# Filler matmuls on the PE at the start of the kernel and in the first image's schedule, written to a PSUM corner of ring slot 3

A Trainium2 kernel in raw Bass, reviewed for correctness before it was run.

## The reference

~~~python
import numpy as np
import jax
import jax.numpy as jnp
def _softmax(x, axis=-1):
    return jax.nn.softmax(x, axis=axis)
def _gelu(x):
    return jax.nn.gelu(x, approximate=True)
def _silu(x):
    return jax.nn.silu(x)
def _sigmoid(x):
    return jax.nn.sigmoid(x)
def _layernorm(x, axis=-1, eps=1e-05):
    m = jnp.mean(x, axis=axis, keepdims=True)
    v = jnp.var(x, axis=axis, keepdims=True)
    return (x - m) / jnp.sqrt(v + eps)
def _scatter_add(tgt, idx, src, axis=0):
    return tgt.at[idx].add(src)
def _segment_sum(src, seg, n):
    return jax.ops.segment_sum(src, seg, n)
kernel_name = 'mk_conv_seq_d2_conv_nchw512_r2_33354e'
def setup_inputs(seed: int=0):
    np.random.seed(seed)
    _w = jnp.asarray
    def _rec_inputs():
        import jax
        import jax.numpy as jnp
        _gk = jax.random.key(seed)
        x = -0.0003929 + 0.9999 * jax.random.normal(jax.random.fold_in(_gk, 1), (8, 256, 32, 32), jnp.float32)
        return x
    x = _rec_inputs()
    def _L0_conv_setup():
        import jax, jax.numpy as jnp
        import numpy as np
        key = jax.random.key(seed)
        ks = jax.random.split(key, 8)
        B, C, H, W = (8, 256, 32, 32)
        Cq = C // 8
        x = jax.random.normal(ks[0], (B, C, H, W), dtype=jnp.float32)
        s = 1.0 / np.sqrt(C)
        Wq = jax.random.uniform(ks[1], (Cq, C), jnp.float32, -s, s)
        bq = jax.random.uniform(ks[2], (Cq,), jnp.float32, -s, s)
        Wk = jax.random.uniform(ks[3], (Cq, C), jnp.float32, -s, s)
        bk = jax.random.uniform(ks[4], (Cq,), jnp.float32, -s, s)
        Wv = jax.random.uniform(ks[5], (C, C), jnp.float32, -s, s)
        bv = jax.random.uniform(ks[6], (C,), jnp.float32, -s, s)
        gamma = jnp.float32(0.1) * jnp.ones((1,), jnp.float32)
        return {'x': x, 'Wq': Wq, 'bq': bq, 'Wk': Wk, 'bk': bk, 'Wv': Wv, 'bv': bv, 'gamma': gamma}
    _L0_conv_all = _L0_conv_setup()
    _L0_conv_in = {k: v for k, v in _L0_conv_all.items() if k in ('Wq', 'bq', 'Wk', 'bk', 'Wv', 'bv', 'gamma')}
    del _L0_conv_all
    def _L1_conv_setup():
        import jax, jax.numpy as jnp
        import numpy as np
        import math
        GROUPS = 32
        EPS = 1e-05
        def _group_norm(x, w, b):
            B, C, H, W = x.shape
            xr = x.reshape(B, GROUPS, C // GROUPS, H, W)
            mean = xr.mean(axis=(2, 3, 4), keepdims=True)
            var = xr.var(axis=(2, 3, 4), keepdims=True)
            xn = ((xr - mean) * jax.lax.rsqrt(var + EPS)).reshape(B, C, H, W)
            return xn * w[None, :, None, None] + b[None, :, None, None]
        key = jax.random.key(seed)
        ks = jax.random.split(key, 6)
        C = 256
        B, H, W = (4, 32, 32)
        s = 1.0 / math.sqrt(C)
        return {'x': jax.random.normal(ks[0], (B, C, H, W), dtype=jnp.float32), 'norm_w': jnp.ones((C,), jnp.float32), 'norm_b': jnp.zeros((C,), jnp.float32), 'q_w': jax.random.normal(ks[1], (C, C), jnp.float32) * s, 'q_b': jnp.zeros((C,), jnp.float32), 'k_w': jax.random.normal(ks[2], (C, C), jnp.float32) * s, 'k_b': jnp.zeros((C,), jnp.float32), 'v_w': jax.random.normal(ks[3], (C, C), jnp.float32) * s, 'v_b': jnp.zeros((C,), jnp.float32), 'proj_w': jax.random.normal(ks[4], (C, C), jnp.float32) * s, 'proj_b': jnp.zeros((C,), jnp.float32)}
    _L1_conv_all = _L1_conv_setup()
    _L1_conv_in = {k: v for k, v in _L1_conv_all.items() if k in ('norm_w', 'norm_b', 'q_w', 'q_b', 'k_w', 'k_b', 'v_w', 'v_b', 'proj_w', 'proj_b')}
    del _L1_conv_all
    return {'x': x, 'L0_conv_Wq': _L0_conv_in['Wq'], 'L0_conv_bq': _L0_conv_in['bq'], 'L0_conv_Wk': _L0_conv_in['Wk'], 'L0_conv_bk': _L0_conv_in['bk'], 'L0_conv_Wv': _L0_conv_in['Wv'], 'L0_conv_bv': _L0_conv_in['bv'], 'L0_conv_gamma': _L0_conv_in['gamma'], 'L1_conv_norm_w': _L1_conv_in['norm_w'], 'L1_conv_norm_b': _L1_conv_in['norm_b'], 'L1_conv_q_w': _L1_conv_in['q_w'], 'L1_conv_q_b': _L1_conv_in['q_b'], 'L1_conv_k_w': _L1_conv_in['k_w'], 'L1_conv_k_b': _L1_conv_in['k_b'], 'L1_conv_v_w': _L1_conv_in['v_w'], 'L1_conv_v_b': _L1_conv_in['v_b'], 'L1_conv_proj_w': _L1_conv_in['proj_w'], 'L1_conv_proj_b': _L1_conv_in['proj_b']}
def reference(x, L0_conv_Wq, L0_conv_bq, L0_conv_Wk, L0_conv_bk, L0_conv_Wv, L0_conv_bv, L0_conv_gamma, L1_conv_norm_w, L1_conv_norm_b, L1_conv_q_w, L1_conv_q_b, L1_conv_k_w, L1_conv_k_b, L1_conv_v_w, L1_conv_v_b, L1_conv_proj_w, L1_conv_proj_b):
    import jax
    import jax.numpy as jnp
    def _L0_conv_ref(x, Wq, bq, Wk, bk, Wv, bv, gamma):
        import jax, jax.numpy as jnp
        import numpy as np
        B, C, H, W = x.shape
        N = H * W
        xf = x.reshape(B, C, N)
        q = jnp.einsum('oc,bcn->bno', Wq, xf) + bq
        k = jnp.einsum('oc,bcn->bon', Wk, xf) + bk[None, :, None]
        v = jnp.einsum('oc,bcn->bon', Wv, xf) + bv[None, :, None]
        energy = jnp.einsum('bnc,bcm->bnm', q, k)
        attn = jax.nn.softmax(energy, axis=-1)
        out = jnp.einsum('bcj,bij->bci', v, attn).reshape(B, C, H, W)
        return gamma[0] * out + x
    def _L1_conv_ref(x, norm_w, norm_b, q_w, q_b, k_w, k_b, v_w, v_b, proj_w, proj_b):
        import jax, jax.numpy as jnp
        import numpy as np
        import math
        GROUPS = 32
        EPS = 1e-05
        def _group_norm(x, w, b):
            B, C, H, W = x.shape
            xr = x.reshape(B, GROUPS, C // GROUPS, H, W)
            mean = xr.mean(axis=(2, 3, 4), keepdims=True)
            var = xr.var(axis=(2, 3, 4), keepdims=True)
            xn = ((xr - mean) * jax.lax.rsqrt(var + EPS)).reshape(B, C, H, W)
            return xn * w[None, :, None, None] + b[None, :, None, None]
        B, C, H, W = x.shape
        HW = H * W
        h_ = _group_norm(x, norm_w, norm_b).reshape(B, C, HW)
        q = jnp.einsum('oc,bcn->bon', q_w, h_) + q_b[None, :, None]
        k = jnp.einsum('oc,bcn->bon', k_w, h_) + k_b[None, :, None]
        v = jnp.einsum('oc,bcn->bon', v_w, h_) + v_b[None, :, None]
        scale = 1.0 / math.sqrt(C)
        attn = jnp.einsum('bct,bcs->bts', q, k) * scale
        attn = jax.nn.softmax(attn, axis=-1)
        out = jnp.einsum('bcs,bst->bct', v, attn)
        out = jnp.einsum('oc,bcn->bon', proj_w, out) + proj_b[None, :, None]
        return x + out.reshape(B, C, H, W)
    def _gn(v, G=32, eps=1e-05):
        B_, C_, H_, W_ = v.shape
        g = v.reshape(B_, G, C_ // G, H_, W_)
        m = jnp.mean(g, axis=(2, 3, 4), keepdims=True)
        s = jnp.var(g, axis=(2, 3, 4), keepdims=True)
        return ((g - m) / jnp.sqrt(s + eps)).reshape(v.shape)
    def _ln_c(v, eps=1e-06):
        m = jnp.mean(v, axis=1, keepdims=True)
        s = jnp.var(v, axis=1, keepdims=True)
        return (v - m) / jnp.sqrt(s + eps)
    def _ln_t(v, eps=1e-05):
        m = jnp.mean(v, axis=-1, keepdims=True)
        s = jnp.var(v, axis=-1, keepdims=True)
        return (v - m) / jnp.sqrt(s + eps)
    def _to_tokens(v):
        B_, C_, H_, W_ = v.shape
        return v.reshape(B_, C_, H_ * W_).transpose(0, 2, 1)
    def _from_tokens(t, like):
        B_, C_, H_, W_ = like.shape
        return t.transpose(0, 2, 1).reshape(B_, C_, H_, W_)
    x = _L0_conv_ref(x, L0_conv_Wq, L0_conv_bq, L0_conv_Wk, L0_conv_bk, L0_conv_Wv, L0_conv_bv, L0_conv_gamma)
    x = _L1_conv_ref(x, L1_conv_norm_w, L1_conv_norm_b, L1_conv_q_w, L1_conv_q_b, L1_conv_k_w, L1_conv_k_b, L1_conv_v_w, L1_conv_v_b, L1_conv_proj_w, L1_conv_proj_b)
    return x
_drawn_inputs = setup_inputs
def setup_inputs(seed=0):
    import zlib
    import numpy as np
    out = dict(_drawn_inputs(seed))
    spreads = {'L1_conv_norm_w': (1.0, 0.2),
     'L1_conv_norm_b': (0.0, 0.1),
     'L1_conv_q_b': (0.0, 0.429),
     'L1_conv_k_b': (0.0, 0.8),
     'L1_conv_v_b': (0.0, 0.1),
     'L1_conv_proj_b': (0.0, 0.1)}
    factors = {'L0_conv_Wq': 5.179,
     'L0_conv_bq': 8.0,
     'L0_conv_Wk': 5.073,
     'L0_conv_bk': 8.0,
     'L0_conv_Wv': 5.037,
     'L0_conv_bv': 8.0}
    for name, (base, spread) in spreads.items():
        noise = np.random.default_rng([zlib.crc32(name.encode()), seed]).standard_normal(out[name].shape)
        drawn = base * np.exp(spread * noise) if base else spread * noise
        out[name] = jnp.asarray(drawn.astype(out[name].dtype))
    for name, factor in factors.items():
        out[name] = (out[name] * factor).astype(out[name].dtype)
    return out
~~~

## The kernel before

This version passed the check below.

Parts that the change does not touch are left out, as marked.

~~~python
from contextlib import ExitStack
import concourse.bass as bass
from concourse import mybir
from concourse.alu_op_type import AluOpType as ALU
F32 = mybir.dt.float32
F32R = mybir.dt.float32r
ACT = mybir.ActivationFunctionType
AX_X = mybir.AxisListType.X
IMAGES, C, N = 8, 256, 1024
P = 128
CT = C // P
TILES = N // P
HALF = 512
HALVES = N // HALF
GROUP = 8
EPS = 1e-5
QK = 32
VW = C + 2
PROBS = 3
PT = 4
BANKS = CT * HALVES
class Step:
    def __init__(self, tile=None, values=None, banks_first=2, slots=(0, 1)):
        self.tile, self.values, self.banks_first, self.slots = tile, values, banks_first, slots
        self.early, self.sides, self.late = [], [], []
        self.early_log = self.log = self.shifts = self.hidden = self.hidden_lo = self.split_x = self.split_x_lo = None
        self.statistics = self.evacuate = self.evacuate_at_once = None
        self.take_weights = self.opening = self.rest = False
    def entries(self):
        return [self.tile] * bool(self.tile) + self.early + self.sides + self.late
PLACE = {("qk", 1, 0): 2, ("value0", 0, 2): 3, ("value0", 0, 3): 0, ("value0", 1, 0): 0, ("value0", 1, 1): 0}
PLACE.update({("weights", 0, m): 3 for m in range(4)})
PLACE.update({("value1", IMAGES - 1, m): m for m in (2, 3)})
PLACE.update({("value1", 0, 0): 2, ("value1", 0, 1): 3, ("value1", 0, 2): 2, ("scores", 2, 5): 3,
              ("value1", 0, 3): 2})
HOST = {("qk", 1, 1): ("qk", 1, 0), ("bias", 0, 0): ("value0", 0, 2),
        ("norm", 0, 0): ("qk", 2, 1), ("norm", 0, 1): ("value0", 2, 0)}
HOST.update({("norm", i, m): ("value0", i + 1, 2 + m) for i in range(1, IMAGES - 1) for m in range(2)})
GUEST = {host: guest for guest, host in HOST.items()}
H_LO_HALVES = (0, IMAGES - 1)
def tiles(kind, image, ks):
    return [(kind, image, k) for k in ks]
def first_image():
    start, scores, opening = Step(slots=(0, 1, 2, 3)), Step(slots=(0, 1, 2)), Step()
    start.sides = tiles("qk", 0, (0, 1)) + tiles("value0", 0, (0, 1))
    scores.late = tiles("scores", 0, (0, 1, 2))
    for m in range(4):
        scores.late += tiles("weights", 0, (m,)) + tiles("scores", 0, (3 + m,))
    scores.late += tiles("scores", 0, (7,))
    scores.take_weights = True
    opening.opening = True
    opening.sides = tiles("qk", 1, (0, 1)) + tiles("value0", 0, (2,))
    opening.late = tiles("shift", 0, (0,))
    steps = [Step(("keys", 0, k), (0, 0, k - 2) if k >= 2 else None) for k in range(TILES)]
    steps[0].sides = tiles("bias", 0, (0,))
    steps[0].rest = True
    for k in range(7):
        steps[k + 1].late = tiles("scores", 1, (k,))
    steps[3].sides = tiles("value0", 0, (3,))
    steps[4].sides = tiles("value0", 1, (0,))
    steps[6].sides = tiles("value0", 1, (1,))
    steps[6].split_x = steps[7].split_x_lo = 2
    s8, s9, s10 = Step(None, (0, 0, 6)), Step(None, (0, 0, 7)), Step(("keys", 1, 1))
    s8.early = tiles("scores", 1, (7,))
    s8.early_log = 1
    s8.late = tiles("value0", 1, (2,))
    s9.sides = tiles("shift", 1, (0,))
    s9.late = tiles("keys", 1, (0,)) + tiles("value0", 1, (3,))
    return [start, scores, opening] + steps + [s8, s9, s10]
def second_image():
    steps = [Step(("keys", 1, k), (0, 1, k - 2), 1) for k in range(2, TILES)]
    steps += [Step(None, (0, 1, 6)), Step(None, (0, 1, 7)), Step()]
    s2, s3, s4, s5, s6, s7, e8, e9, e10 = steps
    s4.statistics = 0
    s4.sides = tiles("qk", 2, (0,))
    s5.sides = tiles("qk", 2, (1,)) + tiles("norm", 0, (0,))
    s6.early = tiles("scores", 2, (0,))
    s6.sides = tiles("value0", 2, (0,)) + tiles("norm", 0, (1,))
    s7.hidden = s7.hidden_lo = 0
    s7.early = tiles("scores", 2, (1,))
    s7.sides = tiles("value0", 2, (1,))
    e8.banks_first = 4
    e8.sides = tiles("query", 0, (0,))
    e8.late = tiles("scores", 2, (2,))
    e9.banks_first = 4
    e9.sides = tiles("query", 0, (1,))
    e9.late = tiles("scores", 2, (3,))
    e10.sides = tiles("value1", 0, (0,)) + tiles("scores", 2, (4,)) + tiles("value1", 0, (1,))
    ones = [Step(("logits", 0, k), (1, 0, k - 2) if k >= 2 else None) for k in range(TILES)]
    ones[0].late = tiles("value1", 0, (2,)) + tiles("scores", 2, (5,))
    ones[1].late = tiles("value1", 0, (3,))
    ones[2].statistics = 1
    ones[3].late = tiles("scores", 2, (6,))
    ones[4].sides = tiles("value0", 2, (2,)) + tiles("norm", 1, (0,))
    ones[4].late = tiles("scores", 2, (7,))
    ones[4].log = ones[5].shifts = 2
    ones[5].sides = tiles("value0", 2, (3,)) + tiles("norm", 1, (1,))
    ones[6].sides = tiles("shift", 2, (0,))
    ones[5].split_x = ones[6].split_x_lo = 3
    return steps + ones
def turn(i):
    steps = [Step() for _ in range(2 * TILES)]
    has = lambda image: 0 <= image < IMAGES
    for s, step in enumerate(steps):
        if s < TILES and has(i):
            step.tile = ("keys", i, s)
        if s >= TILES and has(i - 1):
            step.tile = ("logits", i - 1, s - TILES)
        back = (s - 2) % (2 * TILES)
        layer, image = back // TILES, i - back // TILES - (s < 2)
        if has(image):
            step.values = (layer, image, back % TILES)
        if s < TILES:
            step.banks_first = 1
    if has(i + 1):
        steps[0].late = tiles("qk", i + 1, (0,))
        steps[3].banks_first = 0
        steps[3].sides = tiles("qk", i + 1, (1,))
        for k, s in enumerate((4, 5, 6, 7)):
            steps[s].early = tiles("scores", i + 1, (k,))
        for k, s in enumerate((8, 9, 11, 12)):
            steps[s].late = tiles("scores", i + 1, (4 + k,))
        for m, s in enumerate((9, 11, 12, 13)):
            steps[s].sides = tiles("value0", i + 1, (m,))
        steps[12].log = steps[13].shifts = i + 1
        steps[14].sides = tiles("shift", i + 1, (0,))
    if has(i - 1):
        for m, s in enumerate((4, 5)):
            steps[s].sides = tiles("query", i - 1, (m,))
        for m, s in enumerate((6, 7, 8)):
            steps[s].sides = tiles("value1", i - 1, (m,))
        steps[14].late = tiles("value1", i - 1, (3,))
        steps[1].hidden = steps[2].hidden_lo = i - 1
    if i == IMAGES:
        steps[0].hidden, steps[1].hidden = i - 1, None
        steps[0].hidden_lo, steps[2].hidden_lo = i - 1, None
        steps[8].sides, steps[14].late = [], []
        for m, s in ((2, 8), (3, 9)):
            steps[s].late = tiles("value1", i - 1, (m,))
    if has(i):
        steps[11].statistics = i
        for m, s in enumerate((12, 13)):
            steps[s].sides += tiles("norm", i, (m,))
    if has(i + 2):
        steps[13].split_x, steps[14].split_x_lo = i + 2, i + 2
    return steps
STEPS = first_image() + second_image() + [step for i in range(2, IMAGES + 2) for step in turn(i)]
RING_NO, SLOT, BEFORE, TILE_NO, PHASE_NO = {}, {}, {}, {}, {}
_given, _last = {slot: -1 for slot in range(4)}, {}
for _n, _step in enumerate(STEPS):
    for _entry in _step.entries():
        RING_NO[_entry] = len(RING_NO)
        if _entry in HOST:
            SLOT[_entry], BEFORE[_entry] = SLOT[HOST[_entry]], None
            continue
        _slot = PLACE.get(_entry, min(_step.slots, key=_given.get))
        SLOT[_entry], BEFORE[_entry] = _slot, _last.get(_slot)
        _given[_slot], _last[_slot] = RING_NO[_entry], _entry
        if _entry[0] in ("keys", "logits"):
            TILE_NO[_entry] = len(TILE_NO)
    if _step.values:
        _layer, _image, _k = _step.values
        if _k == 0:
            PHASE_NO[_layer, _image] = len(PHASE_NO)
            for _slot in (2, 3):
                BEFORE[_layer, _image, _slot] = _last.get(_slot)
                _last[_slot] = ("phase", PHASE_NO[_layer, _image], _slot)
        if _k == TILES - 1:
            if _layer == 0 and _image >= 2:
                STEPS[_n + 1].evacuate = (_layer, _image)
            else:
                _step.evacuate_at_once = (_layer, _image)
TILE_OF = list(TILE_NO)
def reader(entry):
    kind, image, m = entry
    return {
        "scores": ("scores_exp", image * TILES + m + 1),
        "keys": ("keys_exp", image * TILES + m + 1),
        "logits": ("logits_exp", image * TILES + m + 1),
        "qk": ("qk_split", image * 2 + m + 1),
        "value0": ("value0_split", image * 4 + m - 1) if image or m >= 2 else ("value0_taken", m + 1),
        "query": ("query_split", image * 2 + m + 1),
        "value1": ("v1_full", image * 4 + m + 1),
        "shift": ("shift_read", image + 1),
        "norm": ("norm_read", image * 2 + m + 1),
        "weights": ("weights_read", 2),
        "phase": ("pv_read", image * BANKS + 2 * (m - 1)),
        "bias": ("bias_read", 1),
    }[kind]
def values_done(tile):
    kind, image, k = tile
    phase = PHASE_NO[int(kind == "logits"), image]
    if k == TILES - 1:
        return "pv_ready", phase * BANKS + BANKS
    return "tile_done", phase * (TILES - 1) + k + 1
SEMAPHORES = (
    "ring_ready", "scores_max", "scores_exp", "log_ready", "shift_ready", "shift_read",
    "keys_exp", "logits_max", "logits_exp", "inv_ready", "p_hi", "p_split", "tile_done",
    "pv_ready", "pv_read", "qk_hi", "qk_split", "value0_taken", "value0_first", "value0_hi", "value0_split", "query_hi", "query_split",
    "v1_full", "v1_hi", "value1_split", "stats_ready", "norm_read", "coef_ready", "h_full", "h_hi", "h_split",
    "x_hi", "x_split", "res0_ready", "res1_ready", "weights_read", "weights_split", "rows_ready", "bias_read",
    "layer0_split", "v0_weights", "small_ready", "ones_ready", "key_hi", "link", "pool_link",
    "wqk_loaded", "wv0_loaded", "weights_loaded", "x_loaded0", "x_loaded1", "x0_loaded", "y_stored")
def build(nc, x, wqk_t, bqk, bk0, wv0_t, bv0, gamma, norm_w, norm_b, wq, bq, wk, bk, wv, bv, wp_t, bp,
          ident, group, y):
    with ExitStack() as ctx:
        def sb(name, shape, dt=F32):
            return ctx.enter_context(nc.sbuf_tensor(name, shape, dt))
        def pair(name, shape):
            return sb(name + "_hi", shape, F32R), sb(name + "_lo", shape, F32R)
        x_in = [sb(f"x_in{j}", [P, CT, N]) for j in range(2)]
        x_hi, x_lo = pair("x", [P, CT, N])
# ... lines 213 to 264 left out
        bv_rows, bq_rows = sb("bv_rows", [P, CT, P]), sb("bq_rows", [P, CT, P])
        ones = sb("ones", [P, P])
        ident_s, group_s = sb("ident_s", [P, P]), sb("group_s", [P, P])
        ident_r = sb("ident_r", [P, P], F32R)
        ring = ctx.enter_context(nc.psum_tensor("ring", [P, 4, N], F32))
        pv_ps = ring[:, 2:4].rearrange("p s (h n) -> p (s h) n", h=2)
        def weight_places(slot):
            return [ring[:, slot, j * HALF:(j + 1) * HALF].rearrange("p (t c) -> p t c", t=CT) for j in range(2)]
        def bias_places(slot):
            out = ring[:, slot, HALF:N]
            return out[:, 0:VW], out[:, VW:VW + CT], out[:, VW + CT:VW + 2 * CT]
        def half_place(entry):
            first = HALF * (entry in HOST)
            return ring[:, SLOT[entry], first:first + HALF]
        def x_split(i):
            return (h_hi, h_lo) if i == 1 else (x_hi, x_lo)
        S = {name: ctx.enter_context(nc.semaphore(name)) for name in SEMAPHORES}
# ... lines 282 to 321 left out
        def _(pool):
            G = nc.gpsimd
# ... lines 324 to 390 left out
            def bias_rows():
                pool.wait_ge(S["weights_loaded"], 16 * 11)
                for rows, b in ((bv_rows, bv_s), (bq_rows, bq_s)):
                    for ct in range(CT):
                        G.tensor_scalar(rows[:, ct], ones[:], b[:, ct:ct + 1], None,
                                        ALU.mult).then_inc(S["rows_ready"], 1)
            def split_weights():
                pool.wait_ge(S["weights_read"], 2)
                for hi, lo, src in ((wqq_hi[:], wqq_lo[:], wqq_f), (wpv_hi[:, :, 0:C], wpv_lo[:, :, 0:C], wpv_f)):
                    link(G.tensor_copy(hi, src))
                    G.tensor_tensor(lo, src, hi.bitcast(F32), ALU.subtract).then_inc(S["weights_split"], 1)
            G.memset(ones[:], 1.0).then_inc(S["ones_ready"], 1)
            G.memset(neg_half[:], -0.5).then_inc(S["ones_ready"], 1)
            G.memset(unit[:], 1.0).then_inc(S["ones_ready"], 1)
            pool.wait_ge(S["ones_ready"], 3)
            small_things()
            first_values0()
# ... lines 408 to 426 left out
        def _(pe):
            mm = nc.tensor.matmul
            def wait(name, n):
                pe.wait_ge(S[name], n)
            def wait_read(entry):
                for got in (entry, GUEST[entry]) if entry in GUEST else (entry,):
                    wait(*reader(got))
                    if got[0] == "qk":
                        wait("key_hi", 2 * got[1] + got[2] + 1)
            def three(out, w_hi, w_lo, m_hi, m_lo, first, last):
                mm(out, w_hi, m_hi, start=first, stop=False)
                mm(out, w_hi, m_lo, start=False, stop=False)
                return mm(out, w_lo, m_hi, start=False, stop=last)
            def scores(i, k, out):
                if k == 0:
                    wait("qk_split", 2 * i + 2)
                    wait("key_hi", 2 * i + 2)
                rows = slice(k * P, (k + 1) * P)
                for cols in half_cols:
                    last = mm(out[:, cols], q4[i % 2][0:96, rows], k4[i % 2][0:96, cols], start=True, stop=True)
                return last
            def keys(i, k, out):
                if i < 2 and k == 0:
                    wait("small_ready", 3)
                if k == 0:
                    wait("shift_read", i + 1)
                rows = slice(k * P, (k + 1) * P)
                for cols in half_cols:
                    last = mm(out[:, cols], k4[i % 2][0:98, rows], q4[i % 2][0:98, cols], start=True, stop=True)
                return last
            def logits(i, k, out):
                if k == 0:
                    wait("query_split", 2 * i + 2)
                rows = slice(k * P, (k + 1) * P)
                for cols in half_cols:
                    for ct in range(CT):
                        last = three(out[:, cols], query_hi[:, ct, rows], query_lo[:, ct, rows],
                                     h_hi[:, ct, cols], h_lo[:, ct, cols], ct == 0, ct == CT - 1)
                return last
            def move_shift(i, out):
                if i == 0:
                    wait("small_ready", 3)
                wait("shift_ready", i + 1)
                for k in range(TILES):
                    last = mm(out[0:2, k * P:(k + 1) * P], shift_pair[:, k], ident_r[:], start=True, stop=True)
                return last
            def project_qk(i, m, out):
                if i == 0 and m == 0:
                    wait("layer0_split", 1)
                wait("x_split", 2 * i + m + 1)
                hi, lo = x_split(i)
                for ct in range(CT):
                    last = three(out, wqk_hi[:, ct], wqk_lo[:, ct], hi[:, ct, half_cols[m]],
                                 lo[:, ct, half_cols[m]], ct == 0, ct == CT - 1)
                return last
            def project_value0(i, m, out):
                if i == 0 and m == 0:
                    wait("v0_weights", 1)
                hi, lo = x_split(i)
                for j in range(2):
                    for ct in range(CT):
                        w = (slice(None), ct, slice((2 * m + j) * P, (2 * m + j + 1) * P))
                        last = three(out[:, j * C:(j + 1) * C], hi[w], lo[w], wv0_hi[:, ct], wv0_lo[:, ct],
                                     ct == 0, ct == CT - 1)
                return last
            def project_query(i, m, out):
                if m == 0:
                    wait("h_split", CT * (i + 1))
                    if i == 0:
                        wait("weights_split", 2)
                for cols in half_cols:
                    for ct in range(CT):
                        w = (slice(None), ct, slice(m * P, (m + 1) * P))
                        last = three(out[:, cols], wqq_hi[w], wqq_lo[w], h_hi[:, ct, cols], h_lo[:, ct, cols],
                                     ct == 0, ct == CT - 1)
                return last
            def project_value1(i, m, out):
                if i == 0 and m == 0:
                    wait("bias_read", 1)
                for j in range(2):
                    for ct in range(CT):
                        w = (slice(None), ct, slice((2 * m + j) * P, (2 * m + j + 1) * P))
                        last = three(out[:, j * HALF:j * HALF + VW], h_hi[w], h_lo[w], wpv_hi[:, ct],
                                     wpv_lo[:, ct], ct == 0, ct == CT - 1)
                return last
            def group_sums(i, m, out):
                if m == 0:
                    wait("stats_ready", i + 1)
                else:
                    wait("norm_read", 2 * i + 1)
                return mm(out, group_s[:], mean_var[:, :, 0] if m == 0 else spread[:], start=True, stop=True)
            def weight_products(m, slot):
                if m == 0:
                    wait("weights_loaded", 16 * 11)
                ct = m % CT
                out = weight_places(slot)[m // CT]
                a, b = ((wq_f, wk_f), (wv_f, wp_f))[m // CT]
                for o in range(CT):
                    last = mm(out[:, ct], a[:, o, ct * P:(ct + 1) * P], b[:, o], start=o == 0, stop=o == CT - 1)
                return last
            def bias_products(slot):
                wait("rows_ready", 4)
                value_b_ps, rowk_ps, query_b_ps = bias_places(slot)
                for o in range(CT):
                    mm(value_b_ps[:, 0:C], bv_rows[:, o], wp_f[:, o], start=o == 0, stop=o == CT - 1)
                for j in range(2):
                    for o in range(CT):
                        mm(value_b_ps[:, C + j:C + j + 1], bq_rows[:, o], bk_s[:, o:o + 1],
                           start=o == 0, stop=o == CT - 1)
                for ct in range(CT):
                    for out, w, b in ((rowk_ps, wq_f, bk_s), (query_b_ps, wk_f, bq_s)):
                        for o in range(CT):
                            last = mm(out[:, ct:ct + 1], w[:, o, ct * P:(ct + 1) * P], b[:, o:o + 1],
                                      start=o == 0, stop=o == CT - 1)
                return last
            def fill(entry):
                kind, i, m = entry
                out = ring[:, SLOT[entry]]
                before = BEFORE[entry]
                if before and not (kind == before[0] == "weights"):
                    wait_read(before)
                if kind == "scores":
                    last = scores(i, m, out)
                elif kind == "keys":
                    last = keys(i, m, out)
                elif kind == "logits":
                    last = logits(i, m, out)
                elif kind == "shift":
                    last = move_shift(i, out)
                elif kind == "qk":
                    last = project_qk(i, m, half_place(entry))
                elif kind == "value0":
                    last = project_value0(i, m, out)
                elif kind == "query":
                    last = project_query(i, m, out)
                elif kind == "value1":
                    last = project_value1(i, m, out)
                elif kind == "norm":
                    last = group_sums(i, m, half_place(entry)[:, 0:CT])
                elif kind == "weights":
                    last = weight_products(m, SLOT[entry])
                else:
                    last = bias_products(SLOT[entry])
                last.then_inc(S["ring_ready"], 1)
            def values(tile, banks):
                layer, i, k = tile
                p, phase = TILE_NO[("keys", "logits")[layer], i, k], PHASE_NO[layer, i]
                v_hi, v_lo = ((v0_hi, v0_lo), (v1_hi, v1_lo))[layer]
                if k % 2 == 0 and 0 in banks:
                    if layer == 1:
                        wait("value1_split", 4 * i + k // 2 + 1)
                    elif i == 0 and k < 4:
                        wait("value0_first", k // 2 + 1)
                    else:
                        wait("value0_split", 4 * i + k // 2 - 1)
                if 0 in banks:
                    wait("p_split", p + 1)
                for b in banks:
                    half, ct = bank_of[b]
                    before = BEFORE[layer, i, 2 + b // 2] if k == 0 else None
                    if before and before[0] == "phase":
                        wait("pv_read", before[1] * BANKS + b + 1)
                    elif before and b % 2 == 0:
                        wait_read(before)
                    w, cols = slice(ct * P, (ct + 1) * P), half_cols[half]
                    last = three(pv_ps[:, b], v_hi[:, k, w], v_lo[:, k, w], pt_hi[p % PT][:, cols],
                                 pt_lo[p % PT][:, cols], k == 0, k == TILES - 1)
                    if k == TILES - 1:
                        last.then_inc(S["pv_ready"], 1)
                    elif b == BANKS - 1:
                        last.then_inc(S["tile_done"], 1)
            for now in STEPS:
                if now.tile:
                    fill(now.tile)
                for entry in now.early:
                    fill(entry)
                if now.values:
                    values(now.values, range(now.banks_first))
                for entry in now.sides:
                    fill(entry)
                if now.values:
                    values(now.values, range(now.banks_first, BANKS))
                for entry in now.late:
                    fill(entry)
        @block.scalar
        def _(act):
            copy, activation = nc.scalar.copy, nc.scalar.activation
            nc.scalar.preload_act_table_set("natural_log_exp_and_others")
            def split_x(i):
                for half in range(HALVES):
                    cols = half_cols[half]
                    if i == 0 and half == 0:
                        act.wait_ge(S["x0_loaded"], 16)
                    else:
                        act.wait_ge(x_loaded[i % 2], x_loads(i))
                    copy(x_hi[:, :, cols], x_in[i % 2][:, :, cols]).then_inc(S["x_hi"], 1)
            def hidden(i):
                act.wait_ge(S["coef_ready"], i + 1)
                for ct in range(CT):
                    activation(h_hi[:, ct], x1[:, ct], ACT.Identity, bias=norm_c[:, ct:ct + 1],
                               scale=norm_a[:, ct:ct + 1]).then_inc(S["h_hi"], 1)
            def exponent(tile):
                kind, i, k = tile
                p, slot = TILE_NO[tile], SLOT[tile]
                if p >= PROBS:
                    act.wait_ge(S["p_split"], p - PROBS + 1)
                if kind == "keys":
                    act.wait_ge(S["ring_ready"], RING_NO[tile] + 1)
                    activation(prob[:, p % PROBS], ring[:, slot], ACT.Exp).then_inc(S["keys_exp"], 1)
                else:
                    act.wait_ge(S["logits_max"], i * TILES + k + 1)
                    activation(prob[:, p % PROBS], ring[:, slot], ACT.Exp, bias=neg_max[:, k % 2:k % 2 + 1],
                               accum_out=row_sum[:, k % 2:k % 2 + 1]).then_inc(S["logits_exp"], 1)
            def prob_hi(tile):
                kind, i, k = tile
                p = TILE_NO[tile]
                if p >= PT:
                    name, n = values_done(TILE_OF[p - PT])
                    act.wait_ge(S[name], n)
                if kind == "keys":
                    act.wait_ge(S["keys_exp"], i * TILES + k + 1)
                    copy(pt_hi[p % PT][:], prob[:, p % PROBS]).then_inc(S["p_hi"], 1)
                else:
                    act.wait_ge(S["inv_ready"], i * TILES + k + 1)
                    activation(pt_hi[p % PT][:], prob[:, p % PROBS], ACT.Identity,
                               scale=row_inv[:, k % 2:k % 2 + 1]).then_inc(S["p_hi"], 1)
            def row_sums(entry):
                _, i, k = entry
                slot = SLOT[entry]
                act.wait_ge(S["scores_max"], i * TILES + k + 1)
                activation(ring[:, slot], ring[:, slot], ACT.Exp, bias=neg_max0[:, k:k + 1],
                           accum_out=row_sum0[:, k:k + 1]).then_inc(S["scores_exp"], 1)
            def log_sums(i):
                act.wait_ge(S["scores_exp"], (i + 1) * TILES)
                activation(log_sum0[:], row_sum0[:], ACT.Ln).then_inc(S["log_ready"], 1)
            def shift_rows(entry):
                _, i, _ = entry
                act.wait_ge(S["ring_ready"], RING_NO[entry] + 1)
                copy(q4[i % 2][96:98], ring[0:2, SLOT[entry]]).then_inc(S["shift_read"], 1)
            def project_hi(entry):
                kind, i, m = entry
                out = ring[:, SLOT[entry]]
                if kind == "value1":
                    act.wait_ge(S["v1_full"], 4 * i + m + 1)
                    copy(v1_hi[:, 2 * m:2 * m + 2], v1_f[:, m % 2]).then_inc(S["v1_hi"], 1)
                if kind == "query":
                    act.wait_ge(S["ring_ready"], RING_NO[entry] + 1)
                    activation(query_hi[:, m], out, ACT.Identity, bias=query_b[:, m:m + 1]).then_inc(S["query_hi"], 1)
                if kind == "value0":
                    act.wait_ge(S["ring_ready"], RING_NO[entry] + 1)
                    got = out[:, 0:HALF].rearrange("p (j n) -> p j n", j=2)
                    if i == 0 and m < 2:
                        copy(v1_f[:, m], got).then_inc(S["value0_taken"], 1)
                    else:
                        copy(v0_hi[:, 2 * m:2 * m + 2], got).then_inc(S["value0_hi"], 1)
                if kind == "qk":
                    query_part(entry)
                    key_part(entry)
            def query_part(entry):
                _, i, m = entry
                act.wait_ge(S["ring_ready"], RING_NO[entry] + 1)
                activation(q4[i % 2][0:64, half_cols[m]], half_place(entry)[0:64], ACT.Identity,
                           bias=bqk_s[0:64]).then_inc(S["qk_hi"], 1)
            def key_part(entry):
                _, i, m = entry
                activation(k4[i % 2][64:96, half_cols[m]], half_place(entry)[96:128], ACT.Identity,
                           bias=bqk_s[96:128]).then_inc(S["key_hi"], 1)
            def opening():
                log_sums(0)
                for m in range(2):
                    query_part(("qk", 1, m))
                shift_rows(("shift", 0, 0))
                key_part(("qk", 1, 0))
            def follow(entry):
                if entry[0] == "keys":
                    exponent(entry)
                    prob_hi(entry)
                elif entry[0] == "scores":
                    row_sums(entry)
                elif entry[0] == "shift":
                    shift_rows(entry)
                else:
                    project_hi(entry)
            split_x(0)
            for now in STEPS:
                if now.opening:
                    opening()
                    continue
                logits = now.tile and now.tile[0] == "logits"
                if logits:
                    exponent(now.tile)
                elif now.tile:
                    follow(now.tile)
                for entry in now.early:
                    follow(entry)
                if now.early_log is not None:
                    log_sums(now.early_log)
                for entry in now.sides:
                    follow(entry)
                if logits:
                    prob_hi(now.tile)
                for entry in now.late:
                    follow(entry)
                if now.log is not None:
                    log_sums(now.log)
                if now.rest:
                    key_part(("qk", 1, 1))
                    project_hi(("value0", 0, 2))
                if now.split_x is not None:
                    split_x(now.split_x)
                if now.hidden is not None:
                    hidden(now.hidden)
        @block.vector
        def _(dve):
            V = nc.vector
            links = [0]
            def link(ins):
                links[0] += 1
                ins.then_inc(S["link"], 1)
                dve.wait_ge(S["link"], links[0])
            def split(hi, lo, src, scale=1.0):
                link(V.tensor_scalar(hi, src, scale, None, ALU.mult))
                return V.scalar_tensor_tensor(lo, src, scale, hi.bitcast(F32), ALU.mult, ALU.subtract)
            scale = C ** -0.5
            def split_x(i):
                for half in range(HALVES):
                    cols = half_cols[half]
                    dve.wait_ge(S["x_hi"], 2 * i + half + 1)
                    V.tensor_tensor(x_lo[:, :, cols], x_in[i % 2][:, :, cols], x_hi[:, :, cols].bitcast(F32),
                                    ALU.subtract).then_inc(S["x_split"], 1)
# ... lines 757 to 785 left out
            def project_lo(entry):
                kind, i, m = entry
                out = ring[:, SLOT[entry]]
                if kind in ("value1", "bias"):
                    dve.wait_ge(S["ring_ready"], RING_NO[entry] + 1)
# ... lines 791 to 830 left out
            def row_max(entry):
                kind, i, k = entry
                src = ring[:, SLOT[entry]]
                dve.wait_ge(S["ring_ready"], RING_NO[entry] + 1)
                if kind == "scores":
                    V.tensor_reduce(neg_max0[:, k:k + 1], src, AX_X, ALU.max, negate=True).then_inc(S["scores_max"], 1)
                else:
                    link(V.tensor_reduce(neg_raw[:, k % 2:k % 2 + 1], src, AX_X, ALU.max, negate=True))
                    V.tensor_scalar(neg_max[:, k % 2:k % 2 + 1], neg_raw[:, k % 2:k % 2 + 1], row_const[:, k:k + 1],
                                    row_const[:, k:k + 1], ALU.subtract, ALU.add).then_inc(S["logits_max"], 1)
# ... lines 841 to 950 left out
def kernel(x, L0_conv_Wq, L0_conv_bq, L0_conv_Wk, L0_conv_bk, L0_conv_Wv, L0_conv_bv, L0_conv_gamma,
# ... lines 952 to 975 left out
    args = {name: nc.dram_tensor(f"in_{name}", a.shape, mybir.dt.from_np(a.dtype), kind="ExternalInput").ap()
            for name, a in arrays.items()}
    args["y"] = nc.dram_tensor("out_y", (IMAGES, C, N), F32, kind="ExternalOutput").ap()
# ... lines 979 to 982 left out
~~~

## The change

The PE clock is gated down when the array idles, so the change fills three idle stretches with throw-away 128-column matmuls of the constant `ones`. There are 48 before the first step while the inputs load, 10 before the first `keys` tile, and 16 behind the third `keys` tile. Their output goes to the last 128 columns of ring slot 3, which no tile's result occupies at those points, and nothing reads it. Real work should then find the array warm, with the results unchanged.

~~~diff
--- before.py
+++ after.py
@@ -24,8 +24,9 @@
         self.tile, self.values, self.banks_first, self.slots = tile, values, banks_first, slots
         self.early, self.sides, self.late = [], [], []
         self.early_log = self.log = self.shifts = self.hidden = self.hidden_lo = self.split_x = self.split_x_lo = None
         self.statistics = self.evacuate = self.evacuate_at_once = None
+        self.busy_before = self.busy_behind = 0
         self.take_weights = self.opening = self.rest = False
     def entries(self):
         return [self.tile] * bool(self.tile) + self.early + self.sides + self.late
 PLACE = {("qk", 1, 0): 2, ("value0", 0, 2): 3, ("value0", 0, 3): 0, ("value0", 1, 0): 0, ("value0", 1, 1): 0}
@@ -53,8 +54,9 @@
     opening.late = tiles("shift", 0, (0,))
     steps = [Step(("keys", 0, k), (0, 0, k - 2) if k >= 2 else None) for k in range(TILES)]
     steps[0].sides = tiles("bias", 0, (0,))
     steps[0].rest = True
+    steps[0].busy_before, steps[2].busy_behind = 10, 16
     for k in range(7):
         steps[k + 1].late = tiles("scores", 1, (k,))
     steps[3].sides = tiles("value0", 0, (3,))
     steps[4].sides = tiles("value0", 1, (0,))
@@ -594,11 +596,20 @@
                     if k == TILES - 1:
                         last.then_inc(S["pv_ready"], 1)
                     elif b == BANKS - 1:
                         last.then_inc(S["tile_done"], 1)
+            def keep_busy(passes):
+                for _ in range(passes):
+                    mm(ring[:, 3, N - P:N], ones[:], ones[:], start=True, stop=True)
+            wait("ones_ready", 1)
+            keep_busy(48)
             for now in STEPS:
+                if now.busy_before:
+                    keep_busy(now.busy_before)
                 if now.tile:
                     fill(now.tile)
+                if now.busy_behind:
+                    keep_busy(now.busy_behind)
                 for entry in now.early:
                     fill(entry)
                 if now.values:
                     values(now.values, range(now.banks_first))
~~~

## The check

The check is the build for the chip, then a run in the instruction-level simulator with its race detector on. The run must end, and the outputs must be finite and agree with the reference within bounds. The ways it can end:

A. it passes
B. a data race: two accesses to the same memory (SBUF, PSUM or DRAM) that nothing orders, a PSUM bank conflict among them
C. a semaphore race: a wait that different increments can meet, or an increment or clear that is not ordered with a wait and can change what the wait sees
D. deadlock or hang: instructions wait on each other for ever, whether the build finds the cycle, the simulator stops, or the run times out
E. NaN or inf turns up in an output or on the way
F. wrong values: finite, but they differ from the reference by more than the check allows
G. a read of memory that was never written or still holds another tile's data, or an access out of bounds
H. the build refuses the kernel: no space, an operand or instruction that the hardware rules do not allow, or a check of the builder such as low-precision accumulation
I. the chip stops the program with an error

## The review, before the run

**Where the fillers write.** `ring` is [P, 4, 1024] fp32, so each slot spans two 2 KiB banks. `ring[:, 3, N - P:N]` is columns 896..1023 of slot 3. That is the second bank of the slot (bank 7) on all four quadrants.

**Operands and flags.** `ones` is a [128, 128] F32 tile, used whole as both operands, with 128 output columns. Plain fp32 matmuls already exist in `group_sums`. Each filler is its own `start=True, stop=True` group.

**`ones_ready`.** The Pool memset of `ones` makes the first of three increments, all from Pool in program order. `wait("ones_ready", 1)` therefore covers that memset. The code already relies on partial waits of this kind, for example DVE on `x_hi`. `ones` is not rewritten in the code shown. The fillers increment nothing, so every other count is unchanged, and no wait is added that could close a cycle.

**First 48.** Nothing has touched bank 7 yet. The first tile in slot 3 is `("value0", 0, 1)`, which uses columns 0..511 only. Safe.

**Ten before `("keys", 0, 0)`.** Bank 7 last held weights 2 and 3. The PE has already filled `("value0", 0, 2)`, whose predecessor in slot 3 is `("weights", 0, 3)`, so it waited for `weights_read` 2. ACT reads `value0` in columns 0..511, which is bank 6. The bias products come later on the same engine. Safe.

**Sixteen behind `("keys", 0, 2)`.** In step 0 the PE wrote `("bias", 0, 0)`, the guest of `("value0", 0, 2)` in slot 3. `bias_places` puts it in `ring[:, slot, HALF:N]`, using columns 512..773 of bank 7. DVE waits for `ring_ready` 22, reads it and signals `bias_read`.

The PE waits for `bias_read` in `values` at b = 2, through `wait_read(before)` and `GUEST`. That is after the fillers. `project_value1` waits for it later still.

The other PE waits between the bias products and the fillers are these:
- `("keys", 0, 1)` (ring number 22, slot 0, after `shift`) waits for `shift_read` 1, from ACT.
- `("scores", 1, 0)` (number 23, slot 1, after `("keys", 0, 0)`) waits for `keys_exp` 1, `qk_split` 4 and `key_hi` 4.
- `("keys", 0, 2)` (number 24, slot 0, after `("keys", 0, 1)`) waits for `keys_exp` 2.

ACT reaches `keys_exp` 2 without any DVE signal later than the bias read, because p = 1 < `PROBS` skips the `p_split` wait. The only DVE signal among them is `qk_split` 4. DVE's opening is not shown, but ACT does both `query_part` calls in its own opening. That suggests DVE splits both `qk` tiles there, before step 0's bias.

So nothing visible orders DVE's read of bank 7 with the PE's filler writes to bank 7. The bytes are disjoint (512..773 against 896..1023), so the fillers overwrite none of the bias values. The bank and quadrants are the same. The Trainium skill's PSUM page says a PE write and a VectorE read of one bank and quadrant collide even at different addresses, and must be guarded by bank. Overlap in time is plausible too: once `qk_split` 4 arrives, the PE needs only two short tiles before the fillers.

**Accumulation.** `values` (0, 0, 0) opens its groups after the 16 fillers, with `start` at k = 0. The bias groups are closed by then. No live `has_written` state is lost, so wrong values are unlikely.

**Least trusted place.** `steps[2].busy_behind` = 16, placed ahead of the `bias_read` wait. The fault is not reported if the hidden DVE code reads the bias before the last `qk` split, or if the detector compares bytes only.

A 0.32, B 0.59, C 0.03, D 0.01, E 0.01, F 0.02, G 0.01, H 0.01, I 0.00

Forecast: B

## The result

The version failed with a data race.

~~~text
PsumBankConflict: PSUM bank conflict (core 0): PE WRITE(ring) and the earlier DVE READ(ring) both use PSUM bank 7, partitions 0-31, and nothing orders them: the earlier instruction is DVE instruction #38 and engine PE is only synchronized with DVE instructions through #29. Two engines may not access one 2048-byte PSUM bank within the same 32-partition quadrant at the same time, reads included and whether or not their bytes overlap (here partitions 0-127 on DVE and 0-127 on PE): the bank is one single-ported RAM per partition and the hardware does not arbitrate. On trn2 the NEFF runs to completion and NRT reports TRAINIUM_NC_ERROR_TYPE_PSUM_COLLISION (NRT_EXEC_COMPLETED_WITH_ERR, code 1004), a colliding read can return corrupted data and a colliding Activation or DVE write is mostly dropped; measured for every pairing of a PE write, an Activation read or write and a DVE read or write in one block, clean across quadrants and across banks. Order the two with a semaphore wait, or put them on different banks. (neuron-cc's scheduler fences such pairs, in a pass concourse does not run; Tile serializes the accesses to each PSUM bank.)
Prior Instruction I-6140 : DVE TensorScalarPtr out=[dt.float32@value_b_set+256:[[258, 128], [1, 2]]] in=[dt.float32@ring_set+3840:[[4096, 128], [1, 2]], 0.0625] op0=AluOpType.mult reverse0=False op1=AluOpType.bypass reverse1=False apply_transpose=False is_tensor_scalar_addr=False is_scalar_tensor_tensor=False is_tensor_tensor_scan=False negate_second_output=False  update:S[bias_read]++1
Current Instruction I-633 :  PE Matmult out=[dt.float32@ring_set+3968:[[4096, 128], [1, 128]]] in=[dt.float32@ones_set:[[128, 128], [1, 128]], dt.float32@ones_set:[[128, 128], [1, 128]]] start_tensor_calc=True stop_tensor_calc=True tile_size=(128, 128) tile_position=(0, 0) 
~~~

## The repair

A later version passed the same check. Against the failing version:

~~~diff
--- before.py
+++ after.py
@@ -19,19 +19,18 @@
 PROBS = 3
 PT = 4
 BANKS = CT * HALVES
 class Step:
     def __init__(self, tile=None, values=None, banks_first=2, slots=(0, 1)):
         self.tile, self.values, self.banks_first, self.slots = tile, values, banks_first, slots
         self.early, self.sides, self.late = [], [], []
         self.early_log = self.log = self.shifts = self.hidden = self.hidden_lo = self.split_x = self.split_x_lo = None
         self.statistics = self.evacuate = self.evacuate_at_once = None
-        self.busy_before = self.busy_behind = 0
         self.take_weights = self.opening = self.rest = False
     def entries(self):
         return [self.tile] * bool(self.tile) + self.early + self.sides + self.late
 PLACE = {("qk", 1, 0): 2, ("value0", 0, 2): 3, ("value0", 0, 3): 0, ("value0", 1, 0): 0, ("value0", 1, 1): 0}
 PLACE.update({("weights", 0, m): 3 for m in range(4)})
 PLACE.update({("value1", IMAGES - 1, m): m for m in (2, 3)})
 PLACE.update({("value1", 0, 0): 2, ("value1", 0, 1): 3, ("value1", 0, 2): 2, ("scores", 2, 5): 3,
               ("value1", 0, 3): 2})
 HOST = {("qk", 1, 1): ("qk", 1, 0), ("bias", 0, 0): ("value0", 0, 2),
@@ -49,19 +48,18 @@
         scores.late += tiles("weights", 0, (m,)) + tiles("scores", 0, (3 + m,))
     scores.late += tiles("scores", 0, (7,))
     scores.take_weights = True
     opening.opening = True
     opening.sides = tiles("qk", 1, (0, 1)) + tiles("value0", 0, (2,))
     opening.late = tiles("shift", 0, (0,))
     steps = [Step(("keys", 0, k), (0, 0, k - 2) if k >= 2 else None) for k in range(TILES)]
     steps[0].sides = tiles("bias", 0, (0,))
     steps[0].rest = True
-    steps[0].busy_before, steps[2].busy_behind = 10, 16
     for k in range(7):
         steps[k + 1].late = tiles("scores", 1, (k,))
     steps[3].sides = tiles("value0", 0, (3,))
     steps[4].sides = tiles("value0", 1, (0,))
     steps[6].sides = tiles("value0", 1, (1,))
     steps[6].split_x = steps[7].split_x_lo = 2
     s8, s9, s10 = Step(None, (0, 0, 6)), Step(None, (0, 0, 7)), Step(("keys", 1, 1))
     s8.early = tiles("scores", 1, (7,))
     s8.early_log = 1
@@ -424,18 +422,21 @@
                 if i + 1 < IMAGES:
                     residual0(i + 1)
                 for m in range(4):
                     split_value1(i, m)
         @block.tensor
         def _(pe):
             mm = nc.tensor.matmul
             def wait(name, n):
                 pe.wait_ge(S[name], n)
+            def keep_busy(out, passes):
+                for _ in range(passes):
+                    mm(out[:, 0:P], ones[:], ones[:], start=True, stop=True)
             def wait_read(entry):
                 for got in (entry, GUEST[entry]) if entry in GUEST else (entry,):
                     wait(*reader(got))
                     if got[0] == "qk":
                         wait("key_hi", 2 * got[1] + got[2] + 1)
             def three(out, w_hi, w_lo, m_hi, m_lo, first, last):
                 mm(out, w_hi, m_hi, start=first, stop=False)
                 mm(out, w_hi, m_lo, start=False, stop=False)
                 return mm(out, w_lo, m_hi, start=False, stop=last)
@@ -591,30 +592,30 @@
                     elif before and b % 2 == 0:
                         wait_read(before)
                     w, cols = slice(ct * P, (ct + 1) * P), half_cols[half]
                     last = three(pv_ps[:, b], v_hi[:, k, w], v_lo[:, k, w], pt_hi[p % PT][:, cols],
                                  pt_lo[p % PT][:, cols], k == 0, k == TILES - 1)
                     if k == TILES - 1:
                         last.then_inc(S["pv_ready"], 1)
                     elif b == BANKS - 1:
                         last.then_inc(S["tile_done"], 1)
-            def keep_busy(passes):
-                for _ in range(passes):
-                    mm(ring[:, 3, N - P:N], ones[:], ones[:], start=True, stop=True)
             wait("ones_ready", 1)
-            keep_busy(48)
+            keep_busy(ring[:, 3], 48)
             for now in STEPS:
-                if now.busy_before:
-                    keep_busy(now.busy_before)
-                if now.tile:
+                if now.tile == ("keys", 0, 0):
+                    wait_read(BEFORE[now.tile])
+                    keep_busy(ring[:, SLOT[now.tile]], 10)
+                if now.values == (0, 0, 0):
                     fill(now.tile)
-                if now.busy_behind:
-                    keep_busy(now.busy_behind)
+                    wait_read(BEFORE[0, 0, 2])
+                    keep_busy(pv_ps[:, 0], 16)
+                elif now.tile:
+                    fill(now.tile)
                 for entry in now.early:
                     fill(entry)
                 if now.values:
                     values(now.values, range(now.banks_first))
                 for entry in now.sides:
                     fill(entry)
                 if now.values:
                     values(now.values, range(now.banks_first, BANKS))
                 for entry in now.late:
~~~

## Which parts matter

Each of these was run through the same check:

- only the part of the repair at lines 58 to 58 (from `steps[0].busy_before, steps[2].busy_behind = 10, 16`) of the failing version: passed the check
- only the part of the repair at lines 433 to 433 (from `def wait_read(entry):`) of the failing version: failed with a data race, as before

## Why

The fault is the second half of `steps[0].busy_before, steps[2].busy_behind = 10, 16`, together with the place the fillers write: `mm(ring[:, 3, N - P:N], ones[:], ones[:], start=True, stop=True)`.

**The two addresses.** The PE output in the message starts at ring element 3968 = 3·1024 + 896, which is slot 3, column 896. The DVE input starts at 3840 = 3·1024 + 768, which is slot 3, column 768. The bytes differ, but columns 512..1023 of slot 3 are one 2 KiB bank, bank 7, and both accesses cover partitions 0-127.

**The DVE read.** `("bias", 0, 0)` is hosted by `("value0", 0, 2)`, which `PLACE` puts in slot 3. `bias_places` gives its first output `out[:, 0:VW]`, columns 512..769. Columns 768 and 769 are the last two, and the instruction scales them by 0.0625 = `C ** -0.5`. It carries `update:S[bias_read]++1`, so it is the instruction that releases the bias region.

**Which fillers.** Only the 16 can be meant. In PE order the 48 and the 10 come before the bias products of step 0. DVE reads the bias only after `ring_ready` reports those products. The 16 come after them, behind `("keys", 0, 2)`.

**The missing order.** `bias_read` reaches the PE through `wait_read(before)` in `values`, at k = 0 and b = 2, through `GUEST`. With `fill(now.tile)`, then `keep_busy(now.busy_behind)`, then `values(...)`, the fillers run ahead of that wait.

Between the bias products and the fillers the PE waits only for `shift_read` 1, `keys_exp` 1, `qk_split` 4, `key_hi` 4 and `keys_exp` 2. None of these follows the bias read. The tool agrees: the read is DVE #38 and the PE is synchronized only through #29.

**The repair.** Removing the line with `10, 16`, alone, passed. That run keeps the 48 fillers in bank 7, so their move to `ring[:, 3]`, columns 0..127 (bank 6), was not needed. It does not separate the 10 from the 16; the order above does.

The full repair keeps all three stretches. It puts the 16 in `pv_ps[:, 0]`, the first bank of slot 2, after `wait_read(BEFORE[0, 0, 2])`. The last tile there is `("qk", 1, 0)` with guest `("qk", 1, 1)`, so the wait asks for `qk_split` 4 and `key_hi` 4. `("scores", 1, 0)` has already waited for both, so the move to another bank is what removes the conflict. The wait states the order where it is needed. The real group that follows begins with `start` at k = 0.

The 10 move to slot 1, which `("keys", 0, 0)` fills next, after `wait_read(BEFORE[now.tile])`. This is a cure: the unordered pair no longer exists.

The part at `def wait_read(entry):` alone failed as before. It adds a second `keep_busy`, which the definition further down replaces.

A `wait("bias_read", 1)` ahead of the 16 in bank 7 would also order the pair. That is not run.

The evidence does not show which wait gives the PE its knowledge of DVE #29, since the DVE code for these steps is left out. It also does not show whether the 10 alone would pass in bank 7.

## On a chip

Yes, if the two overlap in time. The Trainium skill's PSUM page reports that a PE write and a VectorE read of one bank and quadrant, even at disjoint columns, raise `PSUM_COLLISION` (status 1004) and that the read mostly returns wrong data; here that read supplies part of the bias values. No chip run is shown, so whether they would overlap there is open.

## The review in hindsight

The review forecast B and named this pair: DVE's read of the bias in bank 7 against the 16 fillers behind `("keys", 0, 2)`. The deciding step was to treat slot 3's second half as one bank, although columns 512..773 and 896..1023 share no byte. It then listed every PE wait between the bias products and the fillers and found none that follows `bias_read`.

Its ring numbers hold when counted again: bias is 21, so DVE waits for 22; `("keys", 0, 1)`, `("scores", 1, 0)` and `("keys", 0, 2)` are 22, 23 and 24.

It left two things open. One was whether the left-out DVE code reads the bias before the last `qk` split. The message answers that for the instruction that counts: #38 lies beyond the #29 the PE has seen. The other was whether the detector compares bytes only; the message states that it does not. The 0.32 left on A reflects those two points. The first could not be closed from the printed lines; on the second, entry B of the check already names a PSUM bank conflict as a data race.

No real flaw shows in the reasoning that led to the forecast.

## What to carry to other kernels

When throw-away matmuls are added, treat their output as a full PSUM user: find every engine that reads or writes that bank and quadrant, not just those bytes. Then check that the wait which frees the bank stands before the new instruction in the PE's program order; a wait that guards the next real tile may come too late. The run that passed with the full repair put the 10 and the 16 in banks the PE was about to fill, after the wait for their last reader.
